# Final normalisation stage (`dense3`): the scale, shift and normalise work on the fourth row tile of every block moved from VectorE and ScalarE to ScalarE and GpSimd

A Trainium2 kernel in raw Bass, reviewed for correctness before it was run.

## The reference

~~~python
import numpy as np
import jax
import jax.numpy as jnp
def _softmax(x, axis=-1):
    return jax.nn.softmax(x, axis=axis)
def _gelu(x):
    return jax.nn.gelu(x, approximate=True)
def _silu(x):
    return jax.nn.silu(x)
def _sigmoid(x):
    return jax.nn.sigmoid(x)
def _layernorm(x, axis=-1, eps=1e-05):
    m = jnp.mean(x, axis=axis, keepdims=True)
    v = jnp.var(x, axis=axis, keepdims=True)
    return (x - m) / jnp.sqrt(v + eps)
def _scatter_add(tgt, idx, src, axis=0):
    return tgt.at[idx].add(src)
def _segment_sum(src, seg, n):
    return jax.ops.segment_sum(src, seg, n)
kernel_name = 'mk_gnn_resnorm_d2_gnn_r64_f189a7'
def setup_inputs(seed: int=0):
    np.random.seed(seed)
    _w = jnp.asarray
    def _rec_inputs():
        import jax
        import jax.numpy as jnp
        _gk = jax.random.key(seed)
        x = -0.0003713 + 1 * jax.random.normal(jax.random.fold_in(_gk, 1), (50000, 256), jnp.float32)
        src = jax.random.randint(jax.random.fold_in(_gk, 2), (12500,), 0, 50000, jnp.int32)
        dst = jax.random.randint(jax.random.fold_in(_gk, 3), (12500,), 0, 50000, jnp.int32)
        _o = jnp.argsort(dst, stable=True)
        src = src[_o]
        dst = dst[_o]
        edge_attr_256 = 0.000133148 + 1.00009 * jax.random.normal(jax.random.fold_in(_gk, 12), (12500, 256), jnp.float32)
        edge_attr_256_n2 = 0.000133148 + 1.00009 * jax.random.normal(jax.random.fold_in(_gk, 13), (12500, 256), jnp.float32)
        edge_type_2 = jax.random.randint(jax.random.fold_in(_gk, 15), (12500,), 0, 2, jnp.int32)
        return (x, src, dst, edge_attr_256, edge_attr_256_n2, edge_type_2)
    x, src, dst, edge_attr_256, edge_attr_256_n2, edge_type_2 = _rec_inputs()
    def _L0_gnn_setup():
        import jax, jax.numpy as jnp
        import numpy as np
        N, E, H = (50000, 6250, 256)
        EPS = 1e-05
        def _bn(h, g, b):
            mean = h.mean(0)
            var = h.var(0)
            return (h - mean) * jax.lax.rsqrt(var + EPS) * g + b
        key = jax.random.key(seed)
        ks = jax.random.split(key, 12)
        s = 1.0 / np.sqrt(H)
        return {'x': jax.random.normal(ks[0], (N, H), jnp.float32), 'edge_index': jax.random.randint(ks[1], (2, E), 0, N, jnp.int32), 'edge_attr': jax.random.normal(ks[2], (E, H), jnp.float32), 'bases': jax.random.normal(ks[3], (E, H), jnp.float32), 'W_pre': jax.random.normal(ks[4], (H, H), jnp.float32) * s, 'b_pre': jnp.zeros((H,), jnp.float32), 'W1': jax.random.normal(ks[5], (H, H), jnp.float32) * s, 'b1': jnp.zeros((H,), jnp.float32), 'g1': jnp.ones((H,), jnp.float32), 'be1': jnp.zeros((H,), jnp.float32), 'W2': jax.random.normal(ks[6], (H, H), jnp.float32) * s, 'b2': jnp.zeros((H,), jnp.float32), 'g2': jnp.ones((H,), jnp.float32), 'be2': jnp.zeros((H,), jnp.float32)}
    _L0_gnn_all = _L0_gnn_setup()
    _L0_gnn_in = {k: v for k, v in _L0_gnn_all.items() if k in ('W_pre', 'b_pre', 'W1', 'b1', 'g1', 'be1', 'W2', 'b2', 'g2', 'be2')}
    del _L0_gnn_all
    def _L1_gnn_setup():
        import jax, jax.numpy as jnp
        import numpy as np
        N_NODES = 10000
        N_EDGES = 5000
        D = 256
        D_OUT = 256
        NUM_REL = 2
        key = jax.random.key(seed)
        ks = jax.random.split(key, 16)
        s = 1.0 / np.sqrt(D)
        inp = {}
        inp['feat'] = jax.random.normal(ks[0], (N_NODES, D), dtype=jnp.float32)
        inp['src'] = jax.random.randint(ks[1], (N_EDGES,), 0, N_NODES, dtype=jnp.int32)
        inp['dst'] = jax.random.randint(ks[2], (N_EDGES,), 0, N_NODES, dtype=jnp.int32)
        inp['rel'] = jax.random.randint(ks[3], (N_EDGES,), 0, NUM_REL, dtype=jnp.int32)
        inp['W_rel'] = jax.random.normal(ks[4], (NUM_REL, D, D), dtype=jnp.float32) * s
        inp['b_rel'] = jax.random.normal(ks[5], (NUM_REL, D), dtype=jnp.float32) * s
        inp['W_ih'] = jax.random.normal(ks[6], (4 * D, D), dtype=jnp.float32) * s
        inp['b_ih'] = jax.random.normal(ks[7], (4 * D,), dtype=jnp.float32) * s
        inp['b_hh'] = jax.random.normal(ks[8], (4 * D,), dtype=jnp.float32) * s
        h = D // 2
        inp['W1'] = jax.random.normal(ks[9], (h, D), dtype=jnp.float32) * s
        inp['b1'] = jax.random.normal(ks[10], (h,), dtype=jnp.float32) * s
        inp['W2'] = jax.random.normal(ks[11], (h, h), dtype=jnp.float32) * (1.0 / np.sqrt(h))
        inp['b2'] = jax.random.normal(ks[12], (h,), dtype=jnp.float32) * (1.0 / np.sqrt(h))
        inp['W3'] = jax.random.normal(ks[13], (D_OUT, h), dtype=jnp.float32) * (1.0 / np.sqrt(h))
        inp['b3'] = jax.random.normal(ks[14], (D_OUT,), dtype=jnp.float32) * (1.0 / np.sqrt(h))
        return inp
    _L1_gnn_all = _L1_gnn_setup()
    _L1_gnn_in = {k: v for k, v in _L1_gnn_all.items() if k in ('W_rel', 'b_rel', 'W_ih', 'b_ih', 'b_hh', 'W1', 'b1', 'W2', 'b2', 'W3', 'b3')}
    del _L1_gnn_all
    return {'x': x, 'src': src, 'dst': dst, 'edge_attr_256': edge_attr_256, 'edge_attr_256_n2': edge_attr_256_n2, 'edge_type_2': edge_type_2, 'L0_gnn_W_pre': _L0_gnn_in['W_pre'], 'L0_gnn_b_pre': _L0_gnn_in['b_pre'], 'L0_gnn_W1': _L0_gnn_in['W1'], 'L0_gnn_b1': _L0_gnn_in['b1'], 'L0_gnn_g1': _L0_gnn_in['g1'], 'L0_gnn_be1': _L0_gnn_in['be1'], 'L0_gnn_W2': _L0_gnn_in['W2'], 'L0_gnn_b2': _L0_gnn_in['b2'], 'L0_gnn_g2': _L0_gnn_in['g2'], 'L0_gnn_be2': _L0_gnn_in['be2'], 'L1_gnn_W_rel': _L1_gnn_in['W_rel'], 'L1_gnn_b_rel': _L1_gnn_in['b_rel'], 'L1_gnn_W_ih': _L1_gnn_in['W_ih'], 'L1_gnn_b_ih': _L1_gnn_in['b_ih'], 'L1_gnn_b_hh': _L1_gnn_in['b_hh'], 'L1_gnn_W1': _L1_gnn_in['W1'], 'L1_gnn_b1': _L1_gnn_in['b1'], 'L1_gnn_W2': _L1_gnn_in['W2'], 'L1_gnn_b2': _L1_gnn_in['b2'], 'L1_gnn_W3': _L1_gnn_in['W3'], 'L1_gnn_b3': _L1_gnn_in['b3']}
def reference(x, src, dst, edge_attr_256, edge_attr_256_n2, edge_type_2, L0_gnn_W_pre, L0_gnn_b_pre, L0_gnn_W1, L0_gnn_b1, L0_gnn_g1, L0_gnn_be1, L0_gnn_W2, L0_gnn_b2, L0_gnn_g2, L0_gnn_be2, L1_gnn_W_rel, L1_gnn_b_rel, L1_gnn_W_ih, L1_gnn_b_ih, L1_gnn_b_hh, L1_gnn_W1, L1_gnn_b1, L1_gnn_W2, L1_gnn_b2, L1_gnn_W3, L1_gnn_b3):
    import jax
    import jax.numpy as jnp
    def _L0_gnn_ref(x, edge_index, edge_attr, bases, W_pre, b_pre, W1, b1, g1, be1, W2, b2, g2, be2):
        import jax, jax.numpy as jnp
        import numpy as np
        N, E, H = (50000, 6250, 256)
        EPS = 1e-05
        def _bn(h, g, b):
            mean = h.mean(0)
            var = h.var(0)
            return (h - mean) * jax.lax.rsqrt(var + EPS) * g + b
        src_idx, dst_idx = (edge_index[0], edge_index[1])
        edge_feat = jax.nn.gelu((x[src_idx] + edge_attr) @ W_pre + b_pre, approximate=False) * bases
        aggr = jax.ops.segment_sum(edge_feat, dst_idx, num_segments=N)
        y = x + aggr
        h = jnp.maximum(_bn(y @ W1 + b1, g1, be1), 0.0)
        h = jnp.maximum(_bn(h @ W2 + b2, g2, be2), 0.0)
        return y + h
    def _L1_gnn_ref(feat, src, dst, rel, W_rel, b_rel, W_ih, b_ih, b_hh, W1, b1, W2, b2, W3, b3):
        import jax, jax.numpy as jnp
        import numpy as np
        N_NODES = 10000
        N_EDGES = 5000
        D = 256
        D_OUT = 256
        NUM_REL = 2
        n_nodes = feat.shape[0]
        S = feat[src]
        def edge_nn(x, W, b):
            h = jax.nn.relu(x @ W.T + b)
            return jax.nn.relu(h @ W.T + b)
        msgs = jnp.zeros_like(S)
        for r in range(W_rel.shape[0]):
            msgs = jnp.where((rel == r)[:, None], edge_nn(S, W_rel[r], b_rel[r]), msgs)
        agg = jax.ops.segment_sum(msgs, dst, num_segments=n_nodes)
        gates = agg @ W_ih.T + b_ih + b_hh
        i, f, g, o = jnp.split(gates, 4, axis=-1)
        c = jax.nn.sigmoid(i) * jnp.tanh(g)
        hn = jax.nn.sigmoid(o) * jnp.tanh(c)
        x = jax.nn.relu(hn @ W1.T + b1)
        x = jax.nn.relu(x @ W2.T + b2)
        return x @ W3.T + b3
    edge_index = jnp.stack([src, dst])
    x = _layernorm(x + _L0_gnn_ref(x, edge_index, edge_attr_256, edge_attr_256_n2, L0_gnn_W_pre, L0_gnn_b_pre, L0_gnn_W1, L0_gnn_b1, L0_gnn_g1, L0_gnn_be1, L0_gnn_W2, L0_gnn_b2, L0_gnn_g2, L0_gnn_be2), axis=-1)
    x = _layernorm(x + _L1_gnn_ref(x, src, dst, edge_type_2, L1_gnn_W_rel, L1_gnn_b_rel, L1_gnn_W_ih, L1_gnn_b_ih, L1_gnn_b_hh, L1_gnn_W1, L1_gnn_b1, L1_gnn_W2, L1_gnn_b2, L1_gnn_W3, L1_gnn_b3), axis=-1)
    return x
_drawn_inputs = setup_inputs
def setup_inputs(seed=0):
    import zlib
    import numpy as np
    out = dict(_drawn_inputs(seed))
    spreads = {'L0_gnn_b_pre': (0.0, 0.423),
     'L0_gnn_b1': (0.0, 0.8),
     'L0_gnn_g1': (1.0, 0.2),
     'L0_gnn_be1': (0.0, 0.317),
     'L0_gnn_b2': (0.0, 0.8),
     'L0_gnn_g2': (1.0, 0.2),
     'L0_gnn_be2': (0.0, 0.1)}
    factors = {'L1_gnn_W_rel': 3.206,
     'L1_gnn_b_rel': 8.0,
     'L1_gnn_W_ih': 2.732,
     'L1_gnn_b_ih': 8.0,
     'L1_gnn_b_hh': 8.0,
     'L1_gnn_W1': 2.715}
    for name, (base, spread) in spreads.items():
        noise = np.random.default_rng([zlib.crc32(name.encode()), seed]).standard_normal(out[name].shape)
        drawn = base * np.exp(spread * noise) if base else spread * noise
        out[name] = jnp.asarray(drawn.astype(out[name].dtype))
    for name, factor in factors.items():
        out[name] = (out[name] * factor).astype(out[name].dtype)
    return out
~~~

## The kernel before

This version passed the check below.

Parts that the change does not touch are left out, as marked.

~~~python
from dataclasses import dataclass
from contextlib import ExitStack, contextmanager
import numpy as np
import concourse.bass as bass
from concourse import mybir
F32 = mybir.dt.float32
F32R = mybir.dt.float32r
I32 = mybir.dt.int32
U8 = mybir.dt.uint8
ALU = mybir.AluOpType
ACT = mybir.ActivationFunctionType
P = 128
F = 256
FP = 260
C = F // P
J = 4
HELD, KEPT = 4, 17
KEPT_WEIGHTS, KEPT_FREE, FREE_USED = 3, 2, 512
HELD_SUMS = 16
HOLD = HELD + HELD_SUMS
THIRD, THIRDS = 32, 2
B = J * P
EPS = 1e-5
NO_NODE = -5.0
REL, IH, M1, M2, M3, NBLK = 0, 8, 20, 22, 23, 25
GATES = 3
GATE_ROWS = (0, 2, 3)
COLS = 34
# ... lines 29 to 90 left out
def edges0(nc, A, K, S, c, used, block):
    def sb(name, shape, dt=F32):
        return c.enter_context(nc.sbuf_tensor(name, shape, dt))
    def sem(name):
        used.append(nc.alloc_semaphore(name))
# ... lines 96 to 139 left out
    EB = S.EB
    SIDE = 6
# ... lines 142 to 192 left out
    def _(pool):
# ... lines 194 to 204 left out
        pool.wait_ge(zeroed, 1)
        pool.affine_select(out=K.ident[:], in_=K.ident[:], compare_op=ALU.not_equal, fill=1.0, base=0,
                           pattern=[[-1, P]], channel_multiplier=1).then_inc(consts, 1)
        pool.wait_ge(src_full, 16)
        for k in range(3):
            gather(k)
        pool.iota(slot[:], pattern=[[P, S.TC]], base=S.N, channel_multiplier=1).then_inc(consts, 1)
        pool.iota(end_i[:], pattern=[[0, 1]], base=B, channel_multiplier=B).then_inc(consts, 1)
        pool.iota(begin_i[:], pattern=[[B, S.NB]], base=0, channel_multiplier=0).then_inc(consts, 1)
        pool.iota(K.part_i[:], pattern=[[0, 1]], base=0, channel_multiplier=1).then_inc(consts, 1)
        pool.memset(K.minus_half[:], -0.5).then_inc(consts, 1)
        for k in range(3, EB):
# ... lines 217 to 335 left out
    def _(dve):
        t = 0
        link = sem("dve_link")
        def then(ins):
# ... lines 340 to 342 left out
            dve.wait_ge(link, t)
        def add(k):
            dve.wait_ge(turned, k + 1)
            dve.wait_ge(attr_full[k % 4], 16 * (k // 4 + 1))
            dve.tensor_tensor(out=attr[:, k % 4], in0=pT[k % 2][:], in1=attr[:, k % 4], op=ALU.add).then_inc(added, 1)
        def lo(k):
            dve.wait_ge(hi_done, k + 1)
            dve.tensor_tensor(out=e_l[:], in0=attr[:, k % 4], in1=e_h[:].bitcast(F32),
                              op=ALU.subtract).then_inc(lo_done, 1)
        def message(k):
            dve.wait_ge(bases_full[k % 3], 16 * (k // 3 + 1))
            dve.wait_ge(gelu_done, k + 1)
            dve.tensor_tensor(out=msg[:, k % 3], in0=msg[:, k % 3], in1=bases[:, k % 3], op=ALU.mult).then_inc(msg_done, 1)
        def sums(k):
            dve.wait_ge(msg_done, k + 1)
# ... lines 358 to 361 left out
            for cc in range(C):
                start = msg[:, (k - 1) % 3, cc, B - 1:B] if k else 0.0
                last = dve.tensor_tensor_scan(msg[:, k % 3, cc], cont[:, k * B:(k + 1) * B], msg[:, k % 3, cc], start,
                                              ALU.mult, ALU.add)
            last.then_inc(scanned, 1)
        def base_row():
            then(dve.memset(hid4[:], 0.0))
            dve.wait_ge(gates_on, 3)
            dve.tensor_tensor(out=cell[:], in0=gate[:, 0], in1=gate[:, 1], op=ALU.mult).then_inc(cell_done, 1)
            dve.wait_ge(gates_on, 4)
            then(dve.tensor_tensor(out=hid[:], in0=gate[:, 2], in1=cell_t[:], op=ALU.mult))
            dve.tensor_copy(hid4[:], hid[:].rearrange("p (c o) -> p c o", o=1).to_broadcast([P, C, 4])).then_inc(side_ready, 1)
        def first_mlp():
            dve.tensor_scalar(out=a1[:], in0=pS[:, 0, 0:4], scalar1=K.m_b[:, 0:1], scalar2=0.0,
                              op0=ALU.add, op1=ALU.max).then_inc(side_ready, 1)
        def second_mlp():
            dve.tensor_scalar(out=a2[:], in0=pS[:, 0, 0:1].to_broadcast([P, P]), scalar1=K.m_b[:, 1:2], scalar2=0.0,
                              op0=ALU.add, op1=ALU.max).then_inc(side_ready, 1)
        def third_mlp():
            then(dve.tensor_tensor(out=K.base[:], in0=pS[:, 0], in1=b3[:], op=ALU.add))
            then(dve.bn_stats(base_st[:], K.base[:]))
            then(dve.bn_aggr(base_mv[:], base_st[:]))
            for oc in range(C):
                last = dve.tensor_scalar(out=base4[:, oc], in0=pS[:, 1, oc * 4:(oc + 1) * 4], scalar1=K.b3_col[:, oc:oc + 1],
                                         scalar2=base_mv[:, 0:1], op0=ALU.add, op1=ALU.subtract)
            last.then_inc(side_ready, 1)
        def shifted_biases():
            moved = pS[:, 0, 0:2 * C * 4].rearrange("p (n o) -> p n o", o=4)[:, :, 0]
            then(dve.tensor_tensor(out=K.minus_rel_b[:], in0=moved, in1=K.rel_b, op=ALU.subtract))
            for r in range(2):
                for n in (r, r + 2):
                    last = dve.tensor_scalar(out=b4[:, :, n], in0=K.minus_rel_b[:, r * C:(r + 1) * C], scalar1=-1.0,
                                             scalar2=None, op0=ALU.mult)
            last.then_inc(side_ready, 1)
        def message_biases():
            through = pS[:, 0, 0:2 * C * 4].rearrange("p (r c o) -> p r c o", r=2, o=4)
            dve.tensor_tensor(out=K.shift[:], in0=b3[:], in1=K.base[:], op=ALU.subtract)
            dve.tensor_tensor(out=second_bias[:], in0=through[:, 1, :, 1], in1=K.rel_b[:, C:2 * C], op=ALU.add)
            then(dve.tensor_tensor(out=K.msg_b[:], in0=through[:, 0, :, 0], in1=K.rel_b[:, 0:C], op=ALU.add))
            dve.tensor_tensor(out=K.msg_db[:], in0=second_bias[:], in1=K.msg_b[:], op=ALU.subtract).then_inc(side_ready, 1)
        dve.wait_ge(run_full, 32)
# ... lines 403 to 407 left out
        dve.wait_ge(w0_split, 2)
        add(0)
        lo(0)
        add(1)
        dve.wait_ge(consts, 6)
        dve.wait_ge(cols_full, 16)
        dve.tensor_tensor(out=K.gate_b[:], in0=K.cols[:, 0:GATES * C], in1=K.cols[:, GATES * C:2 * GATES * C],
                          op=ALU.add).then_inc(biases, 1)
        dve.wait_ge(index_full, 64)
        dve.wait_ge(rel_i_full, 16)
# ... lines 418 to 425 left out
        then(dve.tensor_tensor(out=pick[:], in0=K.dst_f[:], in1=slot_f[:], op=ALU.subtract))
        then(dve.tensor_tensor(out=pick[:], in0=pick[:], in1=differs[:], op=ALU.mult))
        dve.tensor_tensor(out=K.target[:], in0=pick[:], in1=slot_f[:], op=ALU.add)
        then(dve.tensor_scalar(out=late[:], in0=first_i[0:1, 1:S.early_tiles + 1], scalar1=float(S.first_pieces * S.piece),
                               scalar2=16.0 * (EB - S.first_pieces), op0=ALU.is_ge, op1=ALU.mult))
        dve.tensor_scalar(out=K.copies[:], in0=late[:], scalar1=16.0 * S.first_pieces, scalar2=None, op0=ALU.add)
        then(dve.tensor_copy(end[:], end_i[:]))
        then(dve.tensor_scalar(out=starts_in[:], in0=first_i[:], scalar1=end[:, 0:1], scalar2=None, op0=ALU.is_lt))
        then(dve.tensor_reduce(out=count[:], in_=starts_in[:], axis=mybir.AxisListType.X, op=ALU.add))
        then(dve.tensor_scalar(out=need[:], in0=count[:], scalar1=1.0, scalar2=None, op0=ALU.max))
        then(dve.tensor_scalar(out=begin[:], in0=begin_i[:], scalar1=float(S.last_node), scalar2=None, op0=ALU.min))
        then(dve.tensor_copy(last_dst[:], last_i[:]))
        then(dve.tensor_scalar(out=begun[:], in0=begin[:], scalar1=last_dst[:, 0:1], scalar2=None, op0=ALU.is_le))
        then(dve.tensor_reduce(out=passed_f[:], in_=begun[:], axis=mybir.AxisListType.X, op=ALU.add))
        dve.tensor_copy(passed[:], passed_f[:]).then_inc(need_done, 1)
        for k in range(EB):
            if k + 2 < EB:
                add(k + 2)
            if k + 1 < EB:
                lo(k + 1)
# ... lines 446 to 460 left out
def bn_stats_of(dve, out, psum, tail, S):
    if tail:
        psum = psum.rearrange("p (j q) -> p j q", j=J)[:, :, S.dup:P]
    return dve.bn_stats(out, psum)
def bn_coefficients(sem, sb, K, which, stats, coef, name):
    mv, var, rstd, tmp = (sb(f"{name}_mv", [P, C, 2]), sb(f"{name}_var", [P, C]), sb(f"{name}_rstd", [P, C]),
# ... lines 467 to 471 left out
    def on_vector_part(dve, n):
# ... lines 473 to 476 left out
        if n == THIRDS - 1:
            for m in range(THIRDS):
                to = stats[:, :, THIRDS * THIRD - 1, 3 * m:3 * m + 3]
                dve.memset(to[:, :, 0:1], float(THIRD * B))
                dve.tensor_copy(to[:, :, 1:2], part[:, m, :, 0:1])
                last = dve.tensor_scalar(out=to[:, :, 2:3], in0=part[:, m, :, 1:2], scalar1=float(THIRD * B), scalar2=None, op0=ALU.mult)
            last.then_inc(third, 1)
    def on_vector(dve):
# ... lines 485 to 488 left out
        dve.wait_ge(step, 1)
        dve.tensor_scalar(out=var[:], in0=mv[:, :, 1], scalar1=EPS, scalar2=None, op0=ALU.add).then_inc(var_ready, 1)
        dve.tensor_tensor(out=tmp[:, 0], in0=mv[:, :, 0], in1=b, op=ALU.add).then_inc(step, 1)
        dve.wait_ge(step, 2)
        dve.tensor_tensor(out=tmp[:, 1], in0=b, in1=tmp[:, 0], op=ALU.subtract)
        dve.wait_ge(rstd_ready, 1)
        dve.tensor_tensor(out=coef[:, 0], in0=g, in1=rstd[:], op=ALU.mult).then_inc(step, 1)
        dve.wait_ge(step, 3)
        dve.tensor_tensor(out=tmp[:, 0], in0=tmp[:, 1], in1=coef[:, 0], op=ALU.mult).then_inc(step, 1)
        dve.wait_ge(step, 4)
        dve.tensor_tensor(out=coef[:, 1], in0=tmp[:, 0], in1=be, op=ALU.add).then_inc(ready, 1)
    def on_pool(pool):
        pool.wait_ge(var_ready, 1)
        pool.tensor_tensor(out=rstd[:], in0=var[:], in1=K.minus_half[:, 0:C], op=ALU.pow).then_inc(rstd_ready, 1)
    return ready, on_vector_part, on_vector, on_pool
def scatter_tile(pool, A, K, t, done, bound):
    pool.indirect_dma_start(
        out=A["y"], out_offset=bass.IndirectOffsetOnAxis(ap=K.target[:, t:t + 1], axis=0),
        in_=K.sums[:, t], in_offset=None, compute_op=ALU.add,
        bounds_check=bound, oob_is_err=False).then_inc(done[t % 4], 16)
def scatter_one(pool, A, K, S, t, done, bound):
# ... lines 510 to 526 left out
def dense12(nc, A, K, S, c, used, block, first):
    def sb(name, shape, dt=F32):
        return c.enter_context(nc.sbuf_tensor("d_" + name, shape, dt))
    def sem(name):
        used.append(nc.alloc_semaphore("d_" + name))
        return used[-1]
    NB, ET = S.NB, S.ET
# ... lines 534 to 579 left out
    def _(sp):
        rows = node_rows(A["y"], S)
        def load(n):
            g = loads[n]
# ... lines 584 to 593 left out
            else:
# ... lines 595 to 597 left out
                sp.wait_ge(K.landed, needed)
                got = rows(k)
            sp.dma_start(ring[:, n % 4], got).then_inc(full[n % 4], 16)
        def store(n):
# ... lines 602 to 669 left out
    def _(act):
# ... lines 671 to 676 left out
        def relu(g):
# ... lines 678 to 681 left out
            for cc in range(C):
                last = act.activation(r[:, g % 2, cc], source(g)[:, cc * B:(cc + 1) * B], ACT.Relu,
                                      bias=coef[:, 1, cc:cc + 1], scale=coef[:, 0, cc:cc + 1])
            last.then_inc(relu_done, 1)
        def hi2(g):
# ... lines 687 to 705 left out
        def halve(n):
            act.wait_ge(K.landed, min((n + 1) * J, ET))
            piece = K.sums[:, n * J:(n + 1) * J]
            act.activation(piece, piece, ACT.Copy, scale=-0.5).then_inc(halved, 1)
        hi(0)
        hi(1)
# ... lines 712 to 742 left out
                dve.tensor_copy(part_h[:, g % 2], r[:, g % 2]).then_inc(hi2_vector, 1)
                dve.wait_ge(hi2_vector, g + 1 - NB - on_scalar)
            dve.tensor_tensor(out=part_l[:, g % 2], in0=r[:, g % 2], in1=part_h[:, g % 2].bitcast(F32),
                              op=ALU.subtract).then_inc(lo_done, 1)
        def stats(g):
            k, kept = passes[g][1], K.stats2 if layer2(g) else K.stats
            dve.wait_ge(product, g + 1)
            for cc in range(C):
                last = bn_stats_of(dve, kept[:, cc, k], bank(g)[:, cc], k == NB - 1, S)
            last.then_inc(stats_done, 1)
        lo(0)
        lo(1)
        for g in range(1, NB + 1):
            stats(g - 1)
            if g + 1 < NB:
                lo(g + 1)
            for n in range(THIRDS):
                if passes[g - 1][1] == (n + 1) * THIRD + 1:
                    dve.wait_ge(stats_done, g - 1)
                    coef_part(dve, n)
        dve.wait_ge(stats_done, NB)
        coef_vector(dve)
        parts(NB)
        parts(NB + 1)
        for g in range(NB + 1, 2 * NB + 1):
            if g + 1 < 2 * NB:
                parts(g + 1)
            stats(g - 1)
            for n in range(THIRDS):
                if passes[g - 1][1] == (n + 1) * THIRD + 1:
                    dve.wait_ge(stats_done, g - 1)
                    coef2_part(dve, n)
        dve.wait_ge(stats_done, 2 * NB)
        coef2_vector(dve)
    return SecondStage(stored, halved_in, h_done, coef2_ready, coef2_pool, len(stores), kept_at, [k for _, k in passes[2 * NB - KEPT:]])
def dense3(nc, A, K, S, c, used, block, second):
    def sb(name, shape, dt=F32):
        return c.enter_context(nc.sbuf_tensor(name, shape, dt))
    def sem(name):
        used.append(nc.alloc_semaphore(name))
        return used[-1]
    NB = S.NB
    h2, y, r, u, o, raw_wl, small = K.shared_sums
    order = second.kept + [k for k in range(NB) if k not in second.kept]
    twice = small[:, 0:P]
    st = small[:, P:P + 24 * J].rearrange("p (n j s) -> p n j s", n=4, s=3)
    v, rs = (small[:, 256 + n * 8 * J:256 + (n + 1) * 8 * J].rearrange("p (n j) -> p n j", n=4) for n in range(2))
    nm, nb = (small[:, 320 + n * 4 * J:320 + (n + 1) * 4 * J].rearrange("p (n j) -> p n j", n=4) for n in range(2))
    pN = K.pN
    assert 320 + 2 * 4 * J <= FREE_USED
    h2_full, y_full, o_out = ([sem(f"d3_{name}{n}") for n in range(4)] for name in ("h2_full", "y_full", "o_out"))
    wl_full, wl_split, twice_done, pads_clear = sem("d3_wl_full"), sem("d3_wl_split"), sem("d3_twice"), sem("d3_pads")
    relu_done, summed, st1_done, u_done, st2_done, o_done = (
        sem("d3_relu"), sem("d3_summed"), sem("d3_st1"), sem("d3_u_done"), sem("d3_st2"), sem("d3_o_done"))
    v_done, rs_done, nb_done, root_kept = sem("d3_v_done"), sem("d3_rs_done"), sem("d3_nb_done"), sem("d3_root")
    def real(k):
        return 0 <= k < NB
    def batches(n):
        return n + 4
    @block.sync
    def _(sp):
        rows, out_rows = node_rows(A["y"], S), node_rows(A["out"], S)
        def load(k):
            if k >= KEPT:
                sp.wait_ge(relu_done, k - 3)
                sp.dma_start(h2[:, k % 4], A["h2"][order[k]]).then_inc(h2_full[k % 4], 16)
            if k >= 4:
                sp.wait_ge(summed, k - 3)
            sp.dma_start(y[:, k % 4], rows(order[k])).then_inc(y_full[k % 4], 16)
        def store(k):
            sp.wait_ge(o_done, k + 1)
            sp.wait_ge(root_kept, k + 1)
            some = slice(S.dup if order[k] == NB - 1 else 0, P)
            sp.dma_start(out_rows(order[k])[some], o[some, k % 4].rearrange("p j f -> p (j f)")).then_inc(o_out[k % 4], 16)
        for q in range(4):
            sp.wait_ge(second.halved_in[q], 16 * ((S.ET - 1 - q) // 4 + 1))
        for k in range(4):
            load(k)
        for q in range(4):
            sp.wait_ge(second.stored[q], 16 * ((second.stores - 1 - q) // 4 + 1))
        for k in range(NB + 3):
            if k + 4 < NB:
                load(k + 4)
            if k == NB // 2:
                sp.dma_start(raw_wl[:], A["wt"]).then_inc(wl_full, 16)
            if k >= 3:
                store(k - 3)
        for q in range(4):
            sp.wait_ge(o_out[q], 16 * ((NB - 1 - q) // 4 + 1))
    @block.tensor
    def _(pe):
        pe.wait_ge(twice_done, 1)
        for k in range(NB):
            pe.wait_ge(y_full[k % 4], 16 * (k // 4 + 1))
            if k >= 4:
                pe.wait_ge(u_done, k - 3)
            else:
                pe.wait_ge(second.h_done, 2 * NB - (3, 2, 0, 0)[k])
            for two in range(J // 2):
                pe.matmul(pN[k % 4][:, 2 * two:2 * two + 2].rearrange("p j f -> p (j f)"), twice[:],
                          y[:, k % 4, two * 2 * F:(two + 1) * 2 * F], start=True, stop=False)
            pe.wait_ge(relu_done, k + 1)
            for j in range(J):
                for cc in range(C):
                    last = pe.matmul(pN[k % 4][:, j, cc * P:(cc + 1) * P], r[:, k % 4, cc, j * P:(j + 1) * P], K.ident[:],
                                     start=False, stop=j % 2 == 1 and cc == C - 1)
            last.then_inc(summed, 1)
    @block.scalar
    def _(act):
        def relu(k):
            if k >= KEPT:
                act.wait_ge(h2_full[k % 4], 16 * ((k - KEPT) // 4 + 1))
            else:
                act.wait_ge(second.h_done, 2 * NB - KEPT + k + 1)
            if k >= 4:
                act.wait_ge(summed, k - 3)
            block_k = second.kept_at(k) if k < KEPT else h2[:, k % 4]
            for cc in range(C):
                last = act.activation(r[:, k % 4, cc], block_k[:, cc * B:(cc + 1) * B], ACT.Relu,
                                      bias=K.coef2[:, 1, cc:cc + 1], scale=K.coef2[:, 0, cc:cc + 1])
            last.then_inc(relu_done, 1)
        def normed(k):
            n = (k - 1) % 4
            act.wait_ge(nb_done, k + 1)
            act.wait_ge(u_done, k + 1)
            if k >= 4:
                act.wait_ge(o_out[k % 4], 16 * (k // 4))
            for j in range(J):
                last = act.activation(o[:, k % 4, j, 0:F], u[:, k % 3, j], ACT.Identity, bias=nb[:, n, j:j + 1],
                                      scale=rs[:, n, J + j:J + j + 1])
            last.then_inc(o_done, 1)
        act.wait_ge(second.coef_ready, 1)
        for k in range(6):
            relu(k)
        for k in range(NB):
            normed(k)
            if k + 6 < NB:
                relu(k + 6)
    @block.gpsimd
    def _(pool):
        pool.tensor_scalar(out=twice[:], in0=K.ident[:], scalar1=2.0, scalar2=None, op0=ALU.mult).then_inc(twice_done, 1)
        second.coef_pool(pool)
        pool.memset(o[:, :, :, F:FP], 0.0).then_inc(pads_clear, 1)
        pool.wait_ge(pads_clear, 1)
        for n in range(-3, NB - 1):
            a, b, at = n + 3, n + 1, n % 4
            now = slice(0 if real(a) else J, 2 * J if real(b) else J)
            if real(a):
                pool.wait_ge(st1_done, a + 1)
            if real(b):
                pool.wait_ge(st2_done, b + 1)
            if n >= 1:
                pool.wait_ge(u_done, n)
            if n >= 3:
                pool.wait_ge(o_done, n - 2)
            pool.tensor_scalar(out=v[:, at, now], in0=st[:, at, now, 2], scalar1=1.0 / F, scalar2=EPS,
                               op0=ALU.mult, op1=ALU.add).then_inc(v_done, 1)
            if real(b):
                pool.tensor_scalar(out=nm[:, at], in0=st[:, at, J:2 * J, 1], scalar1=-1.0, scalar2=None, op0=ALU.mult)
            pool.wait_ge(v_done, batches(n))
            pool.tensor_tensor(out=rs[:, at, now], in0=v[:, at, now], in1=K.minus_half[:, now], op=ALU.pow).then_inc(rs_done, 1)
            pool.wait_ge(rs_done, batches(n))
            if real(b):
                pool.tensor_tensor(out=nb[:, at], in0=nm[:, at], in1=rs[:, at, J:2 * J], op=ALU.mult).then_inc(nb_done, 1)
                if b >= 4:
                    pool.wait_ge(o_out[b % 4], 16 * (b // 4))
                pool.tensor_tensor(out=o[:, b % 4, :, F], in0=v[:, at, J:2 * J], in1=rs[:, at, J:2 * J],
                                   op=ALU.mult).then_inc(root_kept, 1)
    @block.vector
    def _(dve):
        def pairs(out, rows):
            for p in range(J // 2):
                last = dve.bn_stats(out[:, 2 * p:2 * p + 2].rearrange("p j s -> p (j s)"),
                                    rows[:, 2 * p:2 * p + 2].rearrange("p j f -> p f j"))
            return last
        def first(k):
            dve.wait_ge(summed, k + 1)
            if k >= 4:
                dve.wait_ge(rs_done, batches(k - 7))
            pairs(st[:, (k - 3) % 4, 0:J], pN[k % 4]).then_inc(st1_done, 1)
        def second(k):
            dve.wait_ge(rs_done, batches(k - 3))
            if k >= 3:
                dve.wait_ge(o_done, k - 2)
            for j in range(J):
                last = dve.scalar_tensor_tensor(out=u[:, k % 3, j], in0=pN[k % 4][:, j], scalar=rs[:, (k - 3) % 4, j:j + 1],
                                                in1=K.base[:], op0=ALU.mult, op1=ALU.add)
            last.then_inc(u_done, 1)
            dve.wait_ge(u_done, k + 1)
            pairs(st[:, (k - 1) % 4, J:2 * J], u[:, k % 3]).then_inc(st2_done, 1)
        for k in range(-3, NB - 1):
            if real(k + 3):
                first(k + 3)
            if real(k + 1):
                second(k + 1)
        dve.wait_ge(root_kept, NB)
        dve.wait_ge(wl_full, 16)
        dve.tensor_copy(K.wl_h[:], raw_wl[:]).then_inc(wl_split, 1)
        dve.wait_ge(wl_split, 1)
        dve.tensor_tensor(out=K.wl_l[:], in0=raw_wl[:], in1=K.wl_h[:].bitcast(F32), op=ALU.subtract)
def edges1(nc, A, K, S):
    with ExitStack() as c:
        used = c.enter_context(stage_semaphores(nc))
        def sb(name, shape, dt=F32):
            return c.enter_context(nc.sbuf_tensor(name, shape, dt))
        def sem(name):
            used.append(nc.alloc_semaphore("e1_" + name))
            return used[-1]
        def part(name, shape):
            return sb(name + "_h", shape, F32R), sb(name + "_l", shape, F32R)
        EB = S.EB
        HELD = 8
        xs, xd = sb("e1_xs", [P, 4, J, FP]), sb("e1_xd", [P, 2, J, FP])
        cont, has = sb("e1_cont", [P, 4, B], U8), sb("e1_has", [P, 4, 2, B], U8)
        bounce = sb("e1_bounce", [P, 2, J, FP])
        xt = part("e1_xt", [P, C, B])
        hid = [sb(f"e1_hid{r}", [P, C, B]) for r in range(2)]
        hidp = [part(f"e1_hidp{r}", [P, C, B]) for r in range(2)]
        msg = sb("e1_msg", [P, 2, C, B])
        aggp = part("e1_aggp", [P, C, B])
        gate = [sb(f"e1_gate{g}", [P, C, B]) for g in range(GATES)]
        cell, cell_t, hn = gate
        hnp = part("e1_hnp", [P, C, B])
        m1, m2 = sb("e1_m1", [P, B]), sb("e1_m2", [P, B])
        m1p, m2p = part("e1_m1p", [P, B]), part("e1_m2p", [P, B])
        u = sb("e1_u", [P, J, F])
        st = sb("e1_st", [P, J, 3])
        v, rs, nm, nb = sb("e1_v", [P, J]), sb("e1_rs", [P, J]), sb("e1_nm", [P, J]), sb("e1_nb", [P, J])
        o = sb("e1_o", [P, HELD, J, FP])
        pX = c.enter_context(nc.psum_tensor("pX", [P, C, B], F32))
        pR = c.enter_context(nc.psum_tensor("pR", [P, C, B], F32))
        pG = c.enter_context(nc.psum_tensor("pG", [P, C, B], F32))
        pM = c.enter_context(nc.psum_tensor("pM", [P, C * B], F32))
        pL = pM[:].rearrange("p (c e) -> p c e", c=C)
        pY = pM[:].rearrange("p (j f) -> p j f", j=J)
        xd_full = [sem(f"xd_full{b}") for b in range(2)]
        xs_first, xs_full = ([sem(f"{n}{b}") for b in range(4)] for n in ("xs_first", "xs_full"))
        o_out = [sem(f"o_out{b}") for b in range(HELD)]
        picked, moved_out = ([sem(f"{n}{b}") for b in range(2)] for n in ("picked", "moved_out"))
        scaled, pads_clear, xd_ready = sem("scaled"), sem("pads_clear"), sem("xd_ready")
        has_full, cont_full = ([sem(f"{n}{b}") for b in range(4)] for n in ("has_full", "cont_full"))
        turned, xt_hi, xt_lo = (sem(n) for n in ("turned", "xt_hi", "xt_lo"))
        rel_done, hid_done, hid_hi, hid_lo = (sem(n) for n in ("rel_done", "hid_done", "hid_hi", "hid_lo"))
        m_done, msg_done, summed, agg_hi, agg_lo = (sem(n) for n in ("m_done", "msg_done", "summed", "agg_hi", "agg_lo"))
        gate_done, gate_on, cell_done, cell_on, hn_done, hn_hi, hn_lo = (
# ... lines 988 to 990 left out
        biased = sem("biased")
        y_done, u_done, st_done, v_done, rs_done, nb_done, o_done = (
            sem(n) for n in ("y_done", "u_done", "st_done", "v_done", "rs_done", "nb_done", "o_done"))
        block = c.enter_context(nc.Block())
        def real(k):
# ... lines 996 to 1037 left out
        def _(pool):
# ... lines 1039 to 1064 left out
            def deviations(k):
                some = slice(0, tiles(k))
                pool.wait_ge(st_done, k + 1)
                if k >= 1:
                    pool.wait_ge(o_done, k)
                pool.tensor_scalar(out=nm[:, some], in0=st[:, some, 1], scalar1=-1.0, scalar2=None, op0=ALU.mult)
                pool.tensor_scalar(out=v[:, some], in0=st[:, some, 2], scalar1=1.0 / F, scalar2=EPS,
                                   op0=ALU.mult, op1=ALU.add).then_inc(v_done, 1)
                pool.wait_ge(v_done, k + 1)
                pool.tensor_tensor(out=rs[:, some], in0=v[:, some], in1=K.minus_half[:, some], op=ALU.pow).then_inc(rs_done, 1)
                pool.wait_ge(rs_done, k + 1)
                pool.tensor_tensor(out=nb[:, some], in0=nm[:, some], in1=rs[:, some], op=ALU.mult).then_inc(nb_done, 1)
            def store(k):
                pool.wait_ge(o_done, k + 1)
                for j in range(tiles(k)):
                    t = k * J + j
                    pool.indirect_dma_start(
                        out=A["out"], out_offset=bass.IndirectOffsetOnAxis(ap=K.target[:, t:t + 1], axis=0),
                        in_=o[:, k % HELD, j], in_offset=None, bounds_check=last_node,
                        oob_is_err=False).then_inc(o_out[k % HELD], 16)
            fetch_src(0)
            fetch_src(1)
# ... lines 1087 to 1113 left out
            for b in range(HELD):
                last = EB - 1 - (EB - 1 - b) % HELD
                pool.wait_ge(o_out[b], rows_out(last))
        @block.tensor
        def _(pe):
# ... lines 1119 to 1203 left out
        def _(act):
# ... lines 1205 to 1250 left out
            def normed(k):
                act.wait_ge(nb_done, k + 1)
                if k >= HELD:
                    act.wait_ge(o_out[k % HELD], rows_out(k - HELD))
                for j in range(tiles(k)):
                    last = act.activation(o[:, k % HELD, j, 0:F], u[:, j], ACT.Identity, bias=nb[:, j:j + 1], scale=rs[:, j:j + 1])
                last.then_inc(o_done, 1)
            for k in range(-2, EB + 1):
# ... lines 1259 to 1287 left out
        def _(dve):
# ... lines 1289 to 1293 left out
            def hidden(k, r, oc):
                dve.wait_ge(has_full[k % 4], 16 * (k // 4 + 1))
                dve.wait_ge(rel_done, C * (2 * k + r) + oc + 1)
                dve.scalar_tensor_tensor(out=hid[r][:, oc, wide(k)], in0=pR[:, oc, wide(k)], scalar=K.minus_rel_b[:, r * C + oc:r * C + oc + 1],
                                         in1=has[:, k % 4, r, wide(k)], op0=ALU.max, op1=ALU.mult).then_inc(hid_done, 1)
            def add_bias(k, cc):
                dve.wait_ge(m_done, C * k + cc + 1)
# ... lines 1301 to 1303 left out
                dve.scalar_tensor_tensor(out=msg[:, k % 2, cc, wide(k)], in0=has[:, k % 4, 1, wide(k)], scalar=K.msg_db[:, cc:cc + 1],
                                         in1=pL[:, cc, wide(k)], op0=ALU.mult, op1=ALU.add).then_inc(biased, 1)
            def sums(k, cc):
                dve.wait_ge(cont_full[k % 4], 16 * (k // 4 + 1))
# ... lines 1308 to 1311 left out
                dve.tensor_tensor_scan(msg[:, k % 2, cc, wide(k)], cont[:, k % 4, wide(k)], msg[:, k % 2, cc, wide(k)], start,
                                       ALU.mult, ALU.add).then_inc(summed, 1)
            def sum_lo(k, cc):
                dve.wait_ge(agg_hi, C * k + cc + 1)
                dve.tensor_tensor(out=aggp[1][:, cc, wide(k)], in0=msg[:, k % 2, cc, wide(k)],
                                  in1=aggp[0][:, cc, wide(k)].bitcast(F32), op=ALU.subtract).then_inc(agg_lo, 1)
            for k in range(-2, EB + 1):
# ... lines 1319 to 1340 left out
                if real(k + 2):
# ... lines 1342 to 1346 left out
                    for j in range(tiles(k + 2)):
                        row = xs[:, b, j]
                        last = dve.tensor_scalar(out=row[:, 0:F], in0=row[:, 0:F], scalar1=row[:, F:F + 1], scalar2=None,
                                                 op0=ALU.mult)
                    last.then_inc(scaled, 1)
                if real(k - 1):
                    dve.wait_ge(xd_full[(k - 1) % 2], rows_in(k - 1))
                    for j in range(tiles(k - 1)):
                        row = xd[:, (k - 1) % 2, j]
                        last = dve.scalar_tensor_tensor(out=row[:, 0:F], in0=row[:, 0:F], scalar=row[:, F:F + 1], in1=K.shift[:],
                                                        op0=ALU.mult, op1=ALU.add)
                    last.then_inc(xd_ready, 1)
                    dve.wait_ge(y_done, k)
# ... lines 1360 to 1362 left out
                    if k >= 2:
                        dve.wait_ge(nb_done, k - 1)
                    some = slice(0, tiles(k - 1))
                    dve.tensor_tensor(out=u[:, some], in0=xd[:, (k - 1) % 2, some, 0:F], in1=pY[:, some],
                                      op=ALU.add).then_inc(u_done, 1)
                    dve.wait_ge(u_done, k)
                    for p in range(tiles(k - 1) // 2):
                        two = slice(2 * p, 2 * p + 2)
                        last = dve.bn_stats(st[:, two].rearrange("p j s -> p (j s)"), u[:, two].rearrange("p j f -> p f j"))
                    last.then_inc(st_done, 1)
                if real(k):
# ... lines 1374 to 1376 left out
                    dve.tensor_tensor(out=cell[:, :, wide(k)], in0=gate[0][:, :, wide(k)], in1=gate[1][:, :, wide(k)],
                                      op=ALU.mult).then_inc(cell_done, 1)
                if real(k + 2):
                    low(xt, pX, k + 2, xt_hi, xt_lo, k + 3)
                if real(k):
                    dve.wait_ge(gate_on, C * (GATES * k + GATES))
                    dve.wait_ge(cell_on, k + 1)
                    dve.tensor_tensor(out=hn[:, :, wide(k)], in0=gate[2][:, :, wide(k)], in1=cell_t[:, :, wide(k)],
                                      op=ALU.mult).then_inc(hn_done, 1)
                    low(hnp, hn, k, hn_hi, hn_lo, k + 1)
                if real(k + 1):
                    add_bias(k + 1, 0)
                    add_bias(k + 1, 1)
class Persistent:
    def __init__(self, nc, c, S):
        def sb(name, shape, dt=F32):
            return c.enter_context(nc.sbuf_tensor("k_" + name, shape, dt))
# ... lines 1394 to 1409 left out
        self.b_pre = self.cols[:, 30:32]
        self.base = sb("base", [P, F])
        self.copied = c.enter_context(nc.semaphore("copied"))
        self.added = [c.enter_context(nc.semaphore(f"added{n}")) for n in range(4)]
        self.landed, self.rows_copied = c.enter_context(nc.semaphore("landed")), c.enter_context(nc.semaphore("rows_copied"))
        self.ring_full = [c.enter_context(nc.semaphore(f"ring_full{n}")) for n in range(4)]
        self.copies = sb("copies", [1, S.early_tiles], I32)
def build(nc, A, nodes, edges):
    S = Shapes(nodes, edges)
    for name, shape in (("y", (S.N, F)), ("x_src", (S.TC * P, FP)),
                        ("h1", (S.NB, P, C * B)), ("h2", (S.NB, P, C * B))):
        A[name] = nc.dram_tensor(f"scratch_{name}", shape, F32, kind="Internal").ap()
    A["cont"] = nc.dram_tensor("scratch_cont", (S.TC * P,), U8, kind="Internal").ap()
    A["has_u8"] = nc.dram_tensor("scratch_has_u8", (2, S.TC * P), U8, kind="Internal").ap()
    A["need"] = nc.dram_tensor("scratch_need", (S.NB,), I32, kind="Internal").ap()
    A["passed"] = nc.dram_tensor("scratch_passed", (S.ET,), I32, kind="Internal").ap()
    with ExitStack() as c:
        def sb(name, shape, dt=F32):
            return nc.sbuf_tensor("k_" + name, shape, dt)
        K = Persistent(nc, c, S)
        with ExitStack() as place:
            bases, cont = (place.enter_context(nc.sbuf_tensor(name, shape, dt, side="right")) for name, shape, dt in (
                ("bases", [P, 3, C, B], F32), ("cont", [P, S.TC * P], U8)))
        with ExitStack() as place:
            held, stats = (place.enter_context(nc.sbuf_tensor(name, shape, F32, side="right")) for name, shape in (
                ("d_held", [P, HELD, C * B]), ("stats", [P, C, S.NB, 6])))
        K.wl_h, K.wl_l = (c.enter_context(nc.sbuf_tensor(name, [P, NBLK, P], F32R, side="right")) for name in ("k_wl_h", "k_wl_l"))
        with ExitStack() as inner:
# ... lines 1438 to 1461 left out
            K.stats, K.stats2 = stats, stats2
            K.pT, K.pN = same_place(
                nc.psum_tensor,
                (("pT0", [P, C, B], F32), ("pT1", [P, C, B], F32), ("pU", [P, C, B], F32), ("pS", [P, J, F], F32)),
# ... lines 1466 to 1474 left out
def laid_out(i):
    E = i["src"].shape[0]
    S = Shapes(i["x"].shape[0], E)
# ... lines 1478 to 1491 left out
    wt = [W_rel[r][chunks[oc], chunks[ic]].T for r in range(2) for ic in range(C) for oc in range(C)]
    wt += [W_ih[rows, chunks[ic]].T for ic in range(C) for rows in gate_chunks]
    wt += [W1[:, chunks[ic]].T for ic in range(C)] + [W2.T] + [W3[chunks[oc]].T for oc in range(C)]
    cols = [i[n][rows].reshape(P, 1) for n in ("L1_gnn_b_ih", "L1_gnn_b_hh") for rows in gate_chunks]
    cols += [columns(i["L1_gnn_b_rel"][r]) for r in range(2)]
    cols += [columns(i["L1_gnn_" + n]) for n in ("b1", "b2")]
# ... lines 1498 to 1510 left out
def kernel(**inputs):
# ... lines 1512 to 1515 left out
    for name, value in laid_out({n: np.asarray(v) for n, v in inputs.items()}).items():
        a = np.ascontiguousarray(value)
        arrays[f"in_{name}"] = a
        A[name] = nc.dram_tensor(f"in_{name}", a.shape, mybir.dt.from_np(a.dtype), kind="ExternalInput").ap()
    nodes, edges = inputs["x"].shape[0], inputs["src"].shape[0]
    A["out"] = nc.dram_tensor("out_0", (nodes, FP), F32, kind="ExternalOutput").ap()
# ... lines 1522 to 1524 left out
~~~

## The change

The change takes load off VectorE in the last dense stage. For row tile `J - 1` of each block, ScalarE scales the PSUM sum by its reciprocal deviation into `u`, GpSimd adds `K.base`, and GpSimd later writes the normalised row tile into `o`. VectorE keeps row tiles 0 to 2 and all the statistics. Three new semaphores, `last_scaled`, `last_moved` and `last_normed`, tie the new steps to the PE, the statistics and the stores.

~~~diff
--- before.py
+++ after.py
@@ -794,8 +794,9 @@
     wl_full, wl_split, twice_done, pads_clear = sem("d3_wl_full"), sem("d3_wl_split"), sem("d3_twice"), sem("d3_pads")
     relu_done, summed, st1_done, u_done, st2_done, o_done = (
         sem("d3_relu"), sem("d3_summed"), sem("d3_st1"), sem("d3_u_done"), sem("d3_st2"), sem("d3_o_done"))
     v_done, rs_done, nb_done, root_kept = sem("d3_v_done"), sem("d3_rs_done"), sem("d3_nb_done"), sem("d3_root")
+    last_scaled, last_moved, last_normed = sem("d3_last_scaled"), sem("d3_last_moved"), sem("d3_last_normed")
     def real(k):
         return 0 <= k < NB
     def batches(n):
         return n + 4
@@ -810,8 +811,9 @@
                 sp.wait_ge(summed, k - 3)
             sp.dma_start(y[:, k % 4], rows(order[k])).then_inc(y_full[k % 4], 16)
         def store(k):
             sp.wait_ge(o_done, k + 1)
+            sp.wait_ge(last_normed, k + 1)
             sp.wait_ge(root_kept, k + 1)
             some = slice(S.dup if order[k] == NB - 1 else 0, P)
             sp.dma_start(out_rows(order[k])[some], o[some, k % 4].rearrange("p j f -> p (j f)")).then_inc(o_out[k % 4], 16)
         for q in range(4):
@@ -835,8 +837,9 @@
         for k in range(NB):
             pe.wait_ge(y_full[k % 4], 16 * (k // 4 + 1))
             if k >= 4:
                 pe.wait_ge(u_done, k - 3)
+                pe.wait_ge(last_scaled, k - 3)
             else:
                 pe.wait_ge(second.h_done, 2 * NB - (3, 2, 0, 0)[k])
             for two in range(J // 2):
                 pe.matmul(pN[k % 4][:, 2 * two:2 * two + 2].rearrange("p j f -> p (j f)"), twice[:],
@@ -866,16 +869,26 @@
             act.wait_ge(nb_done, k + 1)
             act.wait_ge(u_done, k + 1)
             if k >= 4:
                 act.wait_ge(o_out[k % 4], 16 * (k // 4))
-            for j in range(J):
+            for j in range(J - 1):
                 last = act.activation(o[:, k % 4, j, 0:F], u[:, k % 3, j], ACT.Identity, bias=nb[:, n, j:j + 1],
                                       scale=rs[:, n, J + j:J + j + 1])
             last.then_inc(o_done, 1)
+        def scale_last(k):
+            act.wait_ge(rs_done, batches(k - 3))
+            if k >= 3:
+                act.wait_ge(last_normed, k - 2)
+            act.activation(u[:, k % 3, J - 1], pN[k % 4][:, J - 1], ACT.Identity,
+                           scale=rs[:, (k - 3) % 4, J - 1:J]).then_inc(last_scaled, 1)
         act.wait_ge(second.coef_ready, 1)
         for k in range(6):
             relu(k)
+        scale_last(0)
+        scale_last(1)
         for k in range(NB):
+            if k + 2 < NB:
+                scale_last(k + 2)
             normed(k)
             if k + 6 < NB:
                 relu(k + 6)
     @block.gpsimd
@@ -883,8 +896,19 @@
         pool.tensor_scalar(out=twice[:], in0=K.ident[:], scalar1=2.0, scalar2=None, op0=ALU.mult).then_inc(twice_done, 1)
         second.coef_pool(pool)
         pool.memset(o[:, :, :, F:FP], 0.0).then_inc(pads_clear, 1)
         pool.wait_ge(pads_clear, 1)
+        def move_last(k):
+            pool.wait_ge(last_scaled, k + 1)
+            pool.tensor_tensor(out=u[:, k % 3, J - 1], in0=u[:, k % 3, J - 1], in1=K.base[:], op=ALU.add).then_inc(last_moved, 1)
+        def norm_last(k):
+            n = (k - 1) % 4
+            pool.wait_ge(nb_done, k + 1)
+            pool.wait_ge(last_moved, k + 1)
+            if k >= 4:
+                pool.wait_ge(o_out[k % 4], 16 * (k // 4))
+            pool.tensor_scalar(out=o[:, k % 4, J - 1, 0:F], in0=u[:, k % 3, J - 1], scalar1=rs[:, n, 2 * J - 1:2 * J],
+                               scalar2=nb[:, n, J - 1:J], op0=ALU.mult, op1=ALU.add).then_inc(last_normed, 1)
         for n in range(-3, NB - 1):
             a, b, at = n + 3, n + 1, n % 4
             now = slice(0 if real(a) else J, 2 * J if real(b) else J)
             if real(a):
@@ -907,30 +931,39 @@
                 if b >= 4:
                     pool.wait_ge(o_out[b % 4], 16 * (b // 4))
                 pool.tensor_tensor(out=o[:, b % 4, :, F], in0=v[:, at, J:2 * J], in1=rs[:, at, J:2 * J],
                                    op=ALU.mult).then_inc(root_kept, 1)
+            if real(n + 2):
+                move_last(n + 2)
+            if real(n):
+                norm_last(n)
+        norm_last(NB - 1)
     @block.vector
     def _(dve):
-        def pairs(out, rows):
-            for p in range(J // 2):
-                last = dve.bn_stats(out[:, 2 * p:2 * p + 2].rearrange("p j s -> p (j s)"),
-                                    rows[:, 2 * p:2 * p + 2].rearrange("p j f -> p f j"))
-            return last
+        def pair(out, rows, p):
+            return dve.bn_stats(out[:, 2 * p:2 * p + 2].rearrange("p j s -> p (j s)"),
+                                rows[:, 2 * p:2 * p + 2].rearrange("p j f -> p f j"))
         def first(k):
             dve.wait_ge(summed, k + 1)
             if k >= 4:
                 dve.wait_ge(rs_done, batches(k - 7))
-            pairs(st[:, (k - 3) % 4, 0:J], pN[k % 4]).then_inc(st1_done, 1)
+            for p in range(J // 2):
+                last = pair(st[:, (k - 3) % 4, 0:J], pN[k % 4], p)
+            last.then_inc(st1_done, 1)
         def second(k):
             dve.wait_ge(rs_done, batches(k - 3))
             if k >= 3:
                 dve.wait_ge(o_done, k - 2)
-            for j in range(J):
+            for j in range(J - 1):
                 last = dve.scalar_tensor_tensor(out=u[:, k % 3, j], in0=pN[k % 4][:, j], scalar=rs[:, (k - 3) % 4, j:j + 1],
                                                 in1=K.base[:], op0=ALU.mult, op1=ALU.add)
             last.then_inc(u_done, 1)
             dve.wait_ge(u_done, k + 1)
-            pairs(st[:, (k - 1) % 4, J:2 * J], u[:, k % 3]).then_inc(st2_done, 1)
+            for p in range(J // 2):
+                if p == J // 2 - 1:
+                    dve.wait_ge(last_moved, k + 1)
+                last = pair(st[:, (k - 1) % 4, J:2 * J], u[:, k % 3], p)
+            last.then_inc(st2_done, 1)
         for k in range(-3, NB - 1):
             if real(k + 3):
                 first(k + 3)
             if real(k + 1):
~~~

## The check

The check is the build for the chip, then a run in the instruction-level simulator with its race detector on. The run must end, and the outputs must be finite and agree with the reference within bounds. The ways it can end:

A. it passes
B. a data race: two accesses to the same memory (SBUF, PSUM or DRAM) that nothing orders, a PSUM bank conflict among them
C. a semaphore race: a wait that different increments can meet, or an increment or clear that is not ordered with a wait and can change what the wait sees
D. deadlock or hang: instructions wait on each other for ever, whether the build finds the cycle, the simulator stops, or the run times out
E. NaN or inf turns up in an output or on the way
F. wrong values: finite, but they differ from the reference by more than the check allows
G. a read of memory that was never written or still holds another tile's data, or an access out of bounds
H. the build refuses the kernel: no space, an operand or instruction that the hardware rules do not allow, or a check of the builder such as low-precision accumulation
I. the chip stops the program with an error

## The review, before the run

**PSUM `pN` (highest risk).** `pN[k % 4]` is `[P, J, F]` fp32, 4 KiB per partition, so it spans two 2 KiB banks. Row tiles j=0,1 are in the first bank and j=2,3 in the second.

Writers and readers across time:
- The PE refills the buffer for batch k only after `pe.wait_ge(u_done, k - 3)` and the new `pe.wait_ge(last_scaled, k - 3)`. Both readers of batch k-4 are covered.
- `first(k)` reads all four row tiles. `scale_last(k)` waits `rs_done` ≥ k+1, which follows `st1_done`, so these two are ordered.

Within one batch the two readers are not ordered:
- VectorE's `second(k)` starts on `dve.wait_ge(rs_done, batches(k - 3))` and reads `pN[k % 4][:, j]` for j=0,1,2.
- ScalarE's `scale_last(k)` starts on the same value, `act.wait_ge(rs_done, batches(k - 3))`, and reads `pN[k % 4][:, J - 1]`.
- Their other waits (`o_done`, `last_normed`) concern batch k-3.
- No wait puts the VectorE read of j=2 before or after the ScalarE read of j=3.

Those reads cover columns 512–767 and 768–1023: the same bank, all four quadrants, different engines. The Trainium skill's page "PSUM — Partial Sum Buffer" says any two engines on one bank and quadrant collide, two reads at disjoint columns included.

Timing does not close this. `scale_last(k+2)` sits in ScalarE's stream behind `normed(k-1)` and `relu(k+5)`. VectorE reaches j=2 after two other row tiles. Nothing keeps the two apart over NB = 98 batches.

The old code seems to respect the rule. Apart from the waits for their own inputs, the PE's first four refills wait only for `second.h_done`, while VectorE's `stats(g)` waits only for `product`. For `h_done` alone to guard the bank, the producer of `h_done` must already follow `stats_done`.

**`u[:, k % 3, J - 1]`: safe.**
- ScalarE writes, GpSimd adds after `last_scaled` ≥ k+1, and VectorE's second pair reads after `last_moved` ≥ k+1.
- `norm_last(k)` follows `nb_done` ≥ k+1, hence `st2_done`.
- Reuse at k+3 waits `last_normed` ≥ k+1, which covers both the GpSimd and the VectorE reads.
- Row tiles 0–2 keep the old `o_done` guard.

**`rs`, `nb`: safe.**
- GpSimd iteration n overwrites slot n%4. ScalarE's last new read of it is `scale_last(n-1)`.
- GpSimd already waited for that read in `move_last(n-1)`, at iteration n-3.
- `norm_last(n-3)` runs on GpSimd itself before the overwrite and is covered by GpSimd's own `pool.wait_ge(v_done, batches(n))` ahead of it, and `normed(n-3)` is covered by `o_done` ≥ n-2.
- The indices agree: scale column J-1 in slot (k-3)%4, final column 2J-1 in slot (k-1)%4.

**`o`: safe.** GpSimd's j=3 write waits `o_out[k % 4]` at 16·(k//4). The store now waits `o_done`, `last_normed` and `root_kept`, each at k+1.

**Deadlock: none found.**
- `move_last(n+2)` needs `scale_last(n+2)`, which needs `rs_done` ≥ n+3 (iteration n-1) and `last_normed` ≥ n (iteration n-1).
- `st2_done` ≥ n+2 needs `last_moved` ≥ n+2, made at iteration n-1.
- At the start, iteration -2 waits for `scale_last(0)`. Of this stage's own counts, the relus ahead of it need only `summed` ≥ 2.
- At the end, `norm_last(NB - 1)` after the loop makes the NB-th increment.

**Semaphores: safe.** Each new one has a single producer, rises once per batch and reaches NB.

**Numerics and reads: safe.** ScalarE multiplies by `rs` with no bias and GpSimd then adds `K.base`. That is algebraically the old fused expression. Every `u` element is written before `bn_stats` reads it.

**Build: small risk.** The GpSimd operands are all in SBUF, and three more semaphores are modest.

The place that deserves least trust is the pair of unsynchronised reads in the second bank of `pN[k % 4]`.

Chances: A 15%, B 77%, C 1%, D 2%, E 0.5%, F 1%, G 0.5%, H 2%, I 1%.

Forecast: B.

## The result

The version failed with a data race.

~~~text
PsumBankConflict: PSUM bank conflict (core 0): DVE READ(d3_pN0) and the earlier Activation READ(d3_pN0) both use PSUM bank 1, partitions 0-31, and nothing orders them: the earlier instruction is Activation instruction #690 and engine DVE is only synchronized with Activation instructions through #683. Two engines may not access one 2048-byte PSUM bank within the same 32-partition quadrant at the same time, reads included and whether or not their bytes overlap (here partitions 0-127 on Activation and 0-127 on DVE): the bank is one single-ported RAM per partition and the hardware does not arbitrate. On trn2 the NEFF runs to completion and NRT reports TRAINIUM_NC_ERROR_TYPE_PSUM_COLLISION (NRT_EXEC_COMPLETED_WITH_ERR, code 1004), a colliding read can return corrupted data and a colliding Activation or DVE write is mostly dropped; measured for every pairing of a PE write, an Activation read or write and a DVE read or write in one block, clean across quadrants and across banks. Order the two with a semaphore wait, or put them on different banks. (neuron-cc's scheduler fences such pairs, in a pass concourse does not run; Tile serializes the accesses to each PSUM bank.)
Prior Instruction I-14593 : ACT Activation wait:S[d3_rs_done]>=1 out=[dt.float32@d3_u_set+768:[[3072, 128], [1, 256]]] in=[dt.float32@d3_pN0_set+768:[[1024, 128], [1, 256]], 0, dt.float32@d3_free_set+299:[[2880, 128], [1, 1]], 0] func=ActivationFunctionType.Identity  update:S[d3_last_scaled]++1
Current Instruction I-17614 : DVE TensorScalarPtr out=[dt.float32@d3_u_set+512:[[3072, 128], [1, 256]]] in=[dt.float32@d3_pN0_set+512:[[1024, 128], [1, 256]], dt.float32@d3_free_set+298:[[2880, 128], [1, 1]], dt.float32@k_base_set:[[256, 128], [1, 256]]] op0=AluOpType.mult reverse0=False op1=AluOpType.add reverse1=False apply_transpose=False is_tensor_scalar_addr=False is_scalar_tensor_tensor=True is_tensor_tensor_scan=False negate_second_output=False  update:S[d3_u_done]++1
~~~

## The repair

A later version passed the same check. Against the failing version:

~~~diff
--- before.py
+++ after.py
@@ -948,18 +948,20 @@
                 dve.wait_ge(rs_done, batches(k - 7))
             for p in range(J // 2):
                 last = pair(st[:, (k - 3) % 4, 0:J], pN[k % 4], p)
             last.then_inc(st1_done, 1)
         def second(k):
             dve.wait_ge(rs_done, batches(k - 3))
             if k >= 3:
                 dve.wait_ge(o_done, k - 2)
             for j in range(J - 1):
+                if j == J // 2:
+                    dve.wait_ge(last_scaled, k + 1)
                 last = dve.scalar_tensor_tensor(out=u[:, k % 3, j], in0=pN[k % 4][:, j], scalar=rs[:, (k - 3) % 4, j:j + 1],
                                                 in1=K.base[:], op0=ALU.mult, op1=ALU.add)
             last.then_inc(u_done, 1)
             dve.wait_ge(u_done, k + 1)
             for p in range(J // 2):
                 if p == J // 2 - 1:
                     dve.wait_ge(last_moved, k + 1)
                 last = pair(st[:, (k - 1) % 4, J:2 * J], u[:, k % 3], p)
             last.then_inc(st2_done, 1)
~~~

## Why

**The fault.** Before the change VectorE alone read `pN` in this stage, apart from the PE's writes. The change gives row tile `J - 1` to ScalarE:

`act.activation(u[:, k % 3, J - 1], pN[k % 4][:, J - 1], ACT.Identity, scale=rs[:, (k - 3) % 4, J - 1:J])`

VectorE keeps row tiles 0 to 2 with `for j in range(J - 1):`. The work was therefore split at j=3, while the PSUM bank boundary lies at j=2.

A row of `pN[k % 4]` is 4 × 256 fp32, or 4096 bytes. Row tile 2 starts at element 512 (byte 2048) and row tile 3 at element 768. Both lie in the buffer's second bank. The message shows the same offsets: `d3_pN0_set+512` on DVE, `d3_pN0_set+768` on Activation, bank 1.

**Why nothing orders them.** Both engines start on the same GpSimd count, `wait_ge(rs_done, batches(k - 3))`. This puts both reads after the statistics, but not one after the other. VectorE's next wait on the new work, `dve.wait_ge(last_moved, k + 1)`, comes only after the `scalar_tensor_tensor` loop.

**The trip.** The Activation instruction waits `d3_rs_done >= 1`, which is `batches(-3)`, so it is `scale_last(0)`. The DVE instruction increments `d3_u_done`, so it is the last of the loop, j=2.

The numbers fit batch 0 for it too. If standalone waits are not counted, the six relus before `scale_last(0)` make twelve activations, #678 to #689. `relu(2)` is then #682 and #683. VectorE runs `first(0)`, `first(1)` and `first(2)` before `second(0)`. Its last wait there is `summed` ≥ 3, which the PE gives after `relu_done` ≥ 3. That reaches ScalarE exactly through #683, as the message says, and leaves #690 unordered.

VectorE's reads of j=0 and j=1 are in the first bank, which ScalarE does not read in this step, so they draw no complaint.

**The repair.** Two lines do all the work:

`if j == J // 2:`
`dve.wait_ge(last_scaled, k + 1)`

With J = 4 the wait falls just before j=2, the first VectorE read of the second bank. `last_scaled` is incremented by the ScalarE read itself, so at k+1 that read has completed. Row tiles 0 and 1 may still run beside it in the other bank. The reads are now truly ordered, so this is a cure and does not merely silence the check.

It closes no cycle. `scale_last(k)` needs `rs_done` ≥ k+1 and, from k=3, `last_normed` ≥ k-2. Ahead of it in ScalarE's code stand `normed(k-3)` and `relu(k+3)`, which need batch k-3's results, `summed` ≥ k, and DMAs that wait on no later count. None of these needs `second(k)`. The repaired run passed.

The repair changes no other line. `pe.wait_ge(last_scaled, k - 3)` guards the PE's refill and does not order the two reads against each other. After the repair it is implied by `u_done`, because VectorE increments that only after its own wait on `last_scaled`. Removing it is not run.

**Not settled.** Whether the two reads would meet in time at a given batch is not shown. The check objects to missing order, and the message names one pair. What the extra wait costs VectorE is not shown either.

## On a chip

Yes, if the two reads overlap in time: the PSUM page of the Trainium skill and the tool message both say that such reads are not arbitrated, raise `PSUM_COLLISION` (status 1004) and can return wrong data. Wrong values would then go into `u`, the statistics and the output. No chip run of this kernel is shown, so how often they would overlap is open.

## The review in hindsight

The review named the fault and chose the right letter. The deciding step was turning the tile shape into banks: "Row tiles j=0,1 are in the first bank and j=2,3 in the second". It then listed the waits that open each of the two steps and found that both start on the same `rs_done` value. The tool message names exactly this pair: row tile 2 on VectorE against row tile 3 on ScalarE.

It also did not let likely timing stand in for order. It noted that VectorE reaches j=2 only after two other row tiles, and still counted the pair as unordered.

Its deadlock, semaphore and buffer checks agree with the later version, which changed only the one wait and passed. The paragraph on the PE's first four refills and `h_done` is an inference about lines left out. It was hedged, and the argument for the race does not rest on it.

## What to carry to other kernels

When part of the work on one PSUM tile moves to another engine, compute the byte offset of each part and see which 2 KiB bank it falls in. If VectorE and ScalarE share a bank and a 32-partition quadrant, they need a semaphore between them, even when both only read and their columns are disjoint. A common wait on a third engine orders both after that engine, not one after the other. Splitting the work at the bank boundary, or waiting for the other engine's last access just before the first access to the shared bank, can leave the rest parallel; every other access to those banks, the PE's refill included, still has to be checked.
